# A change to a kernel

A Trainium2 kernel in raw Bass. Each change is traced through the code before it is run; then its result is given, and at the end why.

## The inputs

The reference program's inputs, by name, type and shape:

~~~text
x: float32 [64, 128, 128]
adj: float32 [64, 128, 128]
L0_gnn_w_se: float32 [3, 128]
L0_gnn_b_se: float32 [3]
L0_gnn_conv1_w: float32 [128, 128, 1]
L0_gnn_bn1_g: float32 [128]
L0_gnn_bn1_b: float32 [128]
L0_gnn_bn1_m: float32 [128]
L0_gnn_bn1_v: float32 [128]
L0_gnn_conv2_w: float32 [128, 128, 17]
L0_gnn_bn2_g: float32 [128]
L0_gnn_bn2_b: float32 [128]
L0_gnn_bn2_m: float32 [128]
L0_gnn_bn2_v: float32 [128]
L0_gnn_w_msg: float32 [128, 128]
L0_gnn_b_msg: float32 [128]
L0_gnn_w_ih: float32 [384, 256]
L0_gnn_b_ih: float32 [384]
L0_gnn_w_hh: float32 [384, 128]
L0_gnn_b_hh: float32 [384]
L1_gnn_weight: float32 [128, 128]
L1_gnn_bias: float32 [128]
~~~

## The kernel

This version passes the check below. Parts that the changes do not touch are left out, as marked.

~~~python
import concourse.bass as bass
from concourse import mybir
from contextlib import ExitStack
F32 = mybir.dt.float32
F32R = mybir.dt.float32r
ALU = mybir.AluOpType
ACT = mybir.ActivationFunctionType
AX = mybir.AxisListType
B, N, D = 64, 128, 128
GG = 4
W = GG * N
NG = B // GG
TAPS = 17
PAD = TAPS // 2
EPS = 1e-5
S = 3
MS = D + S
SR = 4 * (S + 1)
V_G1, V_B1, V_M1, V_V1, V_G2, V_B2, V_M2, V_V2, V_IR, V_IZ, V_IN, V_HR, V_HZ, V_HN = range(14)
V_SB = 14
V_MASK = V_SB + GG * S
NV = V_MASK + GG
HALF = N // 2
TE, TO = (TAPS + 1) // 2, TAPS // 2
HA = HALF + 2
PW = HALF + TE + 2
PE0, PO0 = PAD // 2, PAD // 2 + 1
def gnn_kernel(nc, x_in, adj_in, vec_in, early_in, conv_in, gate_in, late_in, out):
    ctx = ExitStack()
    with ctx:
        def sb(name, shape, dt=F32):
            return ctx.enter_context(nc.sbuf_tensor(name, shape, dt))
        def pb(name):
            return ctx.enter_context(nc.psum_tensor(name, [128, 512], F32))
        def sem(name):
            return ctx.enter_context(nc.semaphore(name))
        x_all = sb("x_all", [128, B * D])
        adj_all = sb("adj_all", [128, B * N])
        vec = sb("vec", [128, NV])
# ... lines 40 to 50 left out
        w_l1 = late[:, 0:D]
        msg_bias = late[:, D:D + W].rearrange("p (g d) -> p g d", g=GG)
        l1_bias = late[:, D + W:D + 2 * W]
        neg_half = sb("neg_half", [128, GG])
# ... lines 55 to 61 left out
        rz_b = sb("rz_b", [128, 2])
        hn_b = sb("hn_b", [128, 1])
# ... lines 64 to 70 left out
        h_hi = [sb(f"h_hi{i}", [128, W], F32R) for i in range(2)]
        h_lo = [sb(f"h_lo{i}", [128, W], F32R) for i in range(2)]
# ... lines 73 to 93 left out
        xc_hi = sb("xc_hi", [128, W], F32R)
        xc_lo = sb("xc_lo", [128, W], F32R)
        tr = sb("tr", [128, W])
        tz = sb("tz", [128, W])
        ghn = sb("ghn", [128, W])
        rh = sb("rh", [128, W])
        v = sb("v", [128, W])
        nn = sb("nn", [128, W])
        zh = sb("zh", [128, W])
        zn = sb("zn", [128, W])
        oT = sb("oT", [128, W])
        x1 = sb("x1", [128, W])
        x1b = sb("x1b", [128, W])
        st2 = sb("st2", [128, GG, 6])
        mv2 = sb("mv2", [128, GG, 2])
        ve2 = sb("ve2", [128, GG])
        rs2 = sb("rs2", [128, GG])
        hn2 = sb("hn2", [128, W])
        h2 = sb("h2", [128, W])
        uT = sb("uT", [128, W])
        ident = sb("ident", [128, 128])
        pF = pb("pF")
        pH = pb("pH")
        pAC, pB = pb("pAC"), pb("pB")
        ms_front = pF[:, 0:(GG - 1) * MS].rearrange("p (g v) -> p g v", g=GG - 1)
        ms_last = pB[:, W // 2:W // 2 + MS]
        p_turn = pH[:, 0:N]
        pR, pZ, pI, pN = pb("pR"), pb("pZ"), pb("pI"), pb("pN")
        x_loaded = [sem(f"x_loaded{i}") for i in range(2)]
        adj_loaded = [sem(f"adj_loaded{i}") for i in range(2)]
        vec_loaded, early_loaded, conv_loaded, gate_loaded, late_loaded = map(
            sem, ("vec_loaded", "early_loaded", "conv_loaded", "gate_loaded", "late_loaded"))
        stored = sem("stored")
        waits_carried = [sem(f"waits_carried_{e}") for e in ("dve", "pool")]
        half_set, var_set, bnrs_set, bna_set, bnt_set, bnb_set, rzs_set, vecs_set = map(
            sem, ("half_set", "var_set", "bnrs_set", "bna_set", "bnt_set", "bnb_set", "rzs_set", "vecs_set"))
        ident_zero, ident_set, pads_set = map(sem, ("ident_zero", "ident_set", "pads_set"))
# ... lines 131 to 139 left out
                  "lr_set"))
        dist_done, exp_set, att_set = map(sem, ("dist_done", "exp_set", "att_set"))
        msg_done, msgt_set, msg_set = map(sem, ("msg_done", "msgt_set", "msg_set"))
        nmp_done, nhi_set, nlo_set = map(sem, ("nmp_done", "nhi_set", "nlo_set"))
        convA_done, A2_set, base_set, convB_done, B2_set, even_set, conv2_done, ct_set, xchi_set, xclo_set = map(
            sem, ("convA_done", "A2_set", "base_set", "convB_done", "B2_set", "even_set", "conv2_done", "ct_set", "xchi_set", "xclo_set"))
        gates_done = sem("gates_done")
        ghn_set, tz_set, u_set, v_set, nn_set, zh_set, zn_set, oT_set = map(
            sem, ("ghn_set", "tz_set", "u_set", "v_set", "nn_set", "zh_set", "zn_set", "oT_set"))
        o_placed, x1_set, st2_set, mv2_set, ve2_set, rs2_set, hn2_set, h2_set, x1b_set = map(
            sem, ("o_placed", "x1_set", "st2_set", "mv2_set", "ve2_set", "rs2_set", "hn2_set", "h2_set", "x1b_set"))
        uT_done, uT_set, l1_done, out_set = map(sem, ("uT_done", "uT_set", "l1_done", "out_set"))
        def have(eng, s, n):
            if not isinstance(n, int) or n > 0:
                eng.wait_ge(s, n)
        def carry(eng):
            eng.sem_inc(waits_carried[eng is nc.gpsimd], 1)
        def steps(eng, step):
            for t in range(-1, 2):
                step(t, t // 2, t % 2)
            with eng.Fori(1, NG // 2 - 1) as u:
                step(2 * u, u, 0)
                step(2 * u + 1, u, 1)
            for t in range(NG - 2, NG + 1):
                step(t, t // 2, t % 2)
        def live(t, k=0):
            return not isinstance(t, int) or 0 <= t + k < NG
        def conv_part(n, whose=conv):
            return whose[:, (0, TE * D, TAPS * D)[n]:(TE * D, TAPS * D, (TAPS + TO) * D)[n]]
        def cols(g):
            return bass.ds(g * W, W)
        def graph(g, j):
            return bass.ds(g * W + j * N, N)
        def loaded(eng, pair, u, par, k):
            eng.wait_ge(pair[(par + k) % 2], 16 * (u + (par + k) // 2 + 1))
        block = ctx.enter_context(nc.Block())
        @block.sync
        def _(sp):
            sp.dma_start(x_all[:, 0:W], x_in[:, 0:W]).then_inc(x_loaded[0], 16)
            sp.dma_start(early[:], early_in).then_inc(early_loaded, 16)
            sp.dma_start(x_all[:, W:2 * W], x_in[:, W:2 * W]).then_inc(x_loaded[1], 16)
            sp.dma_start(conv[:, 0:TAPS * D], conv_in).then_inc(conv_loaded, 16)
            sp.dma_start(gate, gate_in).then_inc(gate_loaded, 16)
            def load(t, u, par):
                loaded(sp, x_loaded, u, par, 2)
                loaded(sp, adj_loaded, u, par, 2)
                sp.dma_start(x_all[:, cols(t + 4)], x_in[:, cols(t + 4)]).then_inc(x_loaded[par], 16)
                sp.dma_start(adj_all[:, cols(t + 4)], adj_in[:, cols(t + 4)]).then_inc(adj_loaded[par], 16)
            def step(t, u, par):
                if live(t, 4) and not (isinstance(t, int) and t + 4 < 2):
                    load(t, u, par)
                if live(t, -1):
                    sp.wait_ge(out_set, t)
                    sp.dma_start(out[:, cols(t - 1)], x_all[:, cols(t - 1)]).then_inc(stored, 16)
            for t in range(-2, 2):
                step(t, t // 2, t % 2)
            sp.wait_ge(gate_split, 1)
            with sp.Fori(1, NG // 2 - 2) as u:
                step(2 * u, u, 0)
                step(2 * u + 1, u, 1)
            for t in range(NG - 4, NG + 1):
                step(t, t // 2, t % 2)
            sp.wait_ge(stored, 16 * NG)
        @block.tensor
        def _(pe):
            def split_product(acc, w_hi, w_lo, m_hi, m_lo, start, stop):
                pe.matmul(acc, w_hi, m_hi, start=start, stop=False)
                pe.matmul(acc, w_hi, m_lo, start=False, stop=False)
                return pe.matmul(acc, w_lo, m_hi, start=False, stop=stop)
            def conv2_taps(par, product, lo, hi):
                taps = TO if product == 1 else TE
                acc = (pAC[:, 0:GG * HA], pB[:, 0:W // 2], pAC[:, 0:W // 2])[product]
                start, width = ((0, HA), (1, HALF), (1, HALF))[product]
                for k in range(lo, hi):
                    w = k if product == 0 or k == TO and product == 2 else (TE + k if product == 1 else TAPS + k)
                    last = split_product(acc, conv_hi[:, w * D:(w + 1) * D], conv_lo[:, w * D:(w + 1) * D],
                                         c1_hi[par][:, product, :, start + k:start + k + width],
                                         c1_lo[par][:, product, :, start + k:start + k + width],
                                         start=k == 0, stop=k == taps - 1)
                return last
            def gate_part(acc, part, which, m_hi, m_lo, start, stop):
                w = slice((3 * part + which) * D, (3 * part + which + 1) * D)
                return split_product(acc[:], gate_hi[:, w], gate_lo[:, w], m_hi[:], m_lo[:], start, stop)
            def step(t, u, par):
                a, g, d = t + 1, t, t - 1
                other = 1 - par
                def conv_a():
                    if t_is(0):
                        pe.wait_ge(conv_split, 1)
                    have(pe, c1lo_set, g + 1)
                    have(pe, ct_set, g)
                    conv2_taps(par, 0, 0, TE).then_inc(convA_done, 1)
                def conv_b():
                    if t_is(0):
                        pe.wait_ge(conv_split, 2)
                    have(pe, msgt_set, g + 1)
                    conv2_taps(par, 1, 0, TO).then_inc(convB_done, 1)
                def conv_c1():
                    if t_is(0):
                        pe.wait_ge(conv_split, 3)
                    have(pe, A2_set, g + 1)
                    conv2_taps(par, 2, 0, 4)
                def conv_c2():
                    conv2_taps(par, 2, 4, TE).then_inc(conv2_done, 1)
                def x_turn(q):
                    if t_is(-1):
                        pe.wait_ge(ident_set, 1)
                    have(pe, hn_set, q + 1)
                    have(pe, nlo_set, q)
                    for j in range(GG):
                        last = pe.transpose(pF[:, j * N:(j + 1) * N], hn[:, j * N:(j + 1) * N], ident[:])
                    last.then_inc(hT_placed, 1)
                def conv1_messages(q, p):
                    if t_is(-1):
                        pe.wait_ge(early_split, 1)
                    have(pe, hlo_set, q + 1)
                    have(pe, out_set, q - 2)
                    split_product(pH[:], early_hi[:], early_lo[:], h_hi[p][:], h_lo[p][:],
                                  True, True).then_inc(conv1_done, 1)
                    have(pe, B2_set, q)
                    for j in range(GG):
                        last = pe.matmul(ms_last if j == GG - 1 else ms_front[:, j, :],
                                         hT[p][:, j * N:(j + 1) * N], w_ms, start=True, stop=True)
                    last.then_inc(msg_done, 1)
                def rows_turn(q):
                    have(pe, pair_set, q + 1)
                    if live(t, -1):
                        have(pe, x1_set, d + 1)
                    else:
                        have(pe, c1_set, q + 1)
                    pe.transpose(p_turn, pair[:].rearrange("p s g x y v -> p (s g x y v)"), ident[:])\
                      .then_inc(turned, 1)
                def distances(q):
                    have(pe, lr_set, q + 1)
                    have(pe, msgt_set, q + 1)
                    pe.matmul(pF[:], left[:], right[:].rearrange("r g n -> r (g n)"), start=True, stop=True)\
                      .then_inc(dist_done, 1)
                def neighbour_sums(q):
                    have(pe, att_set, q + 1)
                    have(pe, msg_set, q + 1)
                    for j in range(GG):
                        last = pe.matmul(pF[:, j * N:(j + 1) * N], msg[:, j * N:(j + 1) * N],
                                         attT[:, j * N:(j + 1) * N], start=True, stop=True)
                    last.then_inc(nmp_done, 1)
                def gates_h():
                    if t_is(0):
                        pe.wait_ge(gate_split, 1)
                    have(pe, v_set, g)
                    have(pe, tz_set, g)
                    gate_part(pN, 2, 2, h_hi[par], h_lo[par], True, True)
                    gate_part(pR, 2, 0, h_hi[par], h_lo[par], True, False)
                    gate_part(pZ, 2, 1, h_hi[par], h_lo[par], True, False)
                def gates_n():
                    have(pe, nlo_set, g + 1)
                    gate_part(pR, 1, 0, n_hi[par], n_lo[par], False, False)
                    gate_part(pZ, 1, 1, n_hi[par], n_lo[par], False, False)
                    gate_part(pI, 1, 2, n_hi[par], n_lo[par], True, False)
                def gates_c():
                    have(pe, xclo_set, g + 1)
                    gate_part(pR, 0, 0, xc_hi, xc_lo, False, True)
                    gate_part(pZ, 0, 1, xc_hi, xc_lo, False, True)
                    gate_part(pI, 0, 2, xc_hi, xc_lo, False, True).then_inc(gates_done, 1)
                def o_turn():
                    have(pe, oT_set, d + 1)
                    if live(t, 1):
                        have(pe, c1_set, a + 1)
                    else:
                        have(pe, out_set, d)
                    for j in range(GG):
                        last = pe.transpose(pH[:, j * N:(j + 1) * N], oT[:, j * N:(j + 1) * N], ident[:])
                    last.then_inc(o_placed, 1)
                def adj_h2():
                    have(pe, h2_set, d + 1)
                    for j in range(GG):
                        last = pe.matmul(pH[:, j * N:(j + 1) * N], h2[:, j * N:(j + 1) * N],
                                         adj_all[:, graph(d, j)], start=True, stop=True)
                    last.then_inc(uT_done, 1)
                def layer2():
                    have(pe, uT_set, d + 1)
                    if t_is(1):
                        pe.wait_ge(late_loaded, 16)
                    for j in range(GG):
                        last = pe.matmul(pH[:, j * N:(j + 1) * N], uT[:, j * N:(j + 1) * N], w_l1,
                                         start=True, stop=True)
                    last.then_inc(l1_done, 1)
                def t_is(n):
                    return isinstance(t, int) and t == n
                front, middle, back = live(t, 1), live(t), live(t, -1)
                if t_is(-1):
                    x_turn(a)
                    conv1_messages(a, other)
# ... lines 331 to 380 left out
        def _(act):
            act.dma_start(vec[:], vec_in).then_inc(vec_loaded, 16)
            act.dma_start(adj_all[:, 0:W], adj_in[:, 0:W]).then_inc(adj_loaded[0], 16)
            act.dma_start(adj_all[:, W:2 * W], adj_in[:, W:2 * W]).then_inc(adj_loaded[1], 16)
            act.dma_start(late[:], late_in).then_inc(late_loaded, 16)
            act.wait_ge(half_set, 1)
            act.activation(warm[:], neg_half[:, 0:1], ACT.Tanh)
            def step(t, u, par):
                a, g, d = t + 1, t, t - 1
                other = 1 - par
                if live(t):
                    have(act, convA_done, g + 1)
                    have(act, base_set, g)
                    act.activation(A2[:].rearrange("p g m -> p (g m)"), pAC[:, 0:GG * HA], ACT.Identity, bias=0.0,
                                   scale=bn_a[:, 1:2]).then_inc(A2_set, 1)
                if live(t, 1):
                    have(act, hT_placed, a + 1)
                    have(act, zh_set, a - 1)
                    act.activation(hT[other][:], pF[:], ACT.Relu).then_inc(hT_set, 1)
                if live(t):
                    have(act, convB_done, g + 1)
                    have(act, even_set, g)
                    act.activation(B2[:].rearrange("p g m -> p (g m)"), pB[:, 0:W // 2], ACT.Identity, bias=0.0,
                                   scale=bn_a[:, 1:2]).then_inc(B2_set, 1)
                if live(t, 1):
                    if isinstance(t, int) and t == -1:
                        act.wait_ge(conv_loaded, 16)
                        act.activation(conv_part(0, conv_hi), conv_part(0), ACT.Copy).then_inc(conv_rounded, 1)
                        act.wait_ge(pads_set, 1)
                        act.wait_ge(vecs_set, 1)
# ... lines 411 to 415 left out
                    act.activation(c1[:, 1, :, PO0:PO0 + HALF], nodes[:, :, :, 1], ACT.Relu, bias=bn_b[:, 0:1],
                                   scale=bn_a[:, 0:1]).then_inc(c1_set, 1)
                    if isinstance(t, int) and t == -1:
                        act.activation(conv_part(1, conv_hi), conv_part(1), ACT.Copy).then_inc(conv_rounded, 1)
                    have(act, msgt_set, a + 1)
                    have(act, nmp_done, a)
                    act.activation(msg[:], msg_t[:].rearrange("p g d -> p (g d)"), ACT.Relu).then_inc(msg_set, 1)
                    if isinstance(t, int) and t == -1:
                        act.wait_ge(sum_set, 1)
                        act.activation(conv_part(2, conv_hi), conv_part(2), ACT.Copy).then_inc(conv_rounded, 1)
                        act.wait_ge(gate_loaded, 16)
                        act.activation(gate_hi[:], gate, ACT.Copy).then_inc(gate_rounded, 1)
                if live(t, 1):
                    have(act, dist_done, a + 1)
                    have(act, att_set, a)
                    act.activation(expd[:], pF[:], ACT.Exp, scale=-1.0).then_inc(exp_set, 1)
                if live(t, -1):
                    have(act, hn2_set, d + 1)
                    have(act, uT_done, d)
                    act.activation(h2[:], hn2[:], ACT.Relu).then_inc(h2_set, 1)
                if live(t, -1):
                    have(act, uT_done, d + 1)
                    have(act, l1_done, d)
                    act.activation(uT[:], pH[:], ACT.Copy).then_inc(uT_set, 1)
                if live(t):
                    have(act, gates_done, g + 1)
                    act.activation(tr[:], pR[:], ACT.Tanh, bias=rz_b[:, 0:1], scale=0.5)
                    act.activation(ghn[:], pN[:], ACT.Identity, bias=hn_b[:, 0:1], scale=0.5).then_inc(ghn_set, 1)
                    have(act, oT_set, g)
                    act.activation(tz[:], pZ[:], ACT.Tanh, bias=rz_b[:, 1:2], scale=0.5).then_inc(tz_set, 1)
                if live(t, 1):
                    have(act, nmp_done, a + 1)
                    act.activation(n_hi[other][:], pF[:], ACT.Copy).then_inc(nhi_set, 1)
                if live(t):
                    have(act, v_set, g + 1)
                    act.activation(nn[:], v[:], ACT.Tanh, bias=vec[:, V_IN:V_IN + 1], scale=1.0).then_inc(nn_set, 1)
            steps(act, step)
        @block.vector
        def _(dve):
            def conv_low(n):
                dve.wait_ge(conv_rounded, n + 1)
                dve.tensor_tensor(conv_part(n, conv_lo), conv_part(n), conv_part(n, conv_hi).bitcast(F32),
                                  ALU.subtract).then_inc(conv_split, 1)
            def normalise1(t, u, par):
                b = t + 2
                loaded(dve, x_loaded, u, par, 2)
                for j in range(GG):
                    last = dve.bn_stats(st1[:, j, :], x_all[:, graph(b, j)])
                last.then_inc(st1_set, 1)
                have(dve, st1_set, b + 1)
                carry(dve)
                for j in range(GG):
                    last = dve.bn_aggr(mv1[:, j, :], st1[:, j, :])
                last.then_inc(mv1_set, 1)
                have(dve, mv1_set, b + 1)
                dve.tensor_scalar(ve1[:], mv1[:, :, 1], EPS, None, ALU.add).then_inc(ve1_set, 1)
            def apply1(t):
                b = t + 2
                have(dve, rs1_set, b + 1)
                have(dve, hT_placed, b)
                for j in range(GG):
                    last = dve.tensor_scalar(hn[:, j * N:(j + 1) * N], x_all[:, graph(b, j)], mv1[:, j, 0:1],
                                             rs1[:, j:j + 1], ALU.subtract, ALU.mult)
                last.then_inc(hn_set, 1)
            dve.memset(neg_half[:], -0.5).then_inc(half_set, 1)
            normalise1(-2, -1, 0)
            dve.wait_ge(vec_loaded, 16)
            dve.tensor_scalar(bn_var[:, 0:1], vec[:, V_V1:V_V1 + 1], EPS, None, ALU.add)
            dve.tensor_scalar(bn_var[:, 1:2], vec[:, V_V2:V_V2 + 1], EPS, None, ALU.add).then_inc(var_set, 1)
            dve.tensor_tensor(rz_s[:], vec[:, V_IR:V_IZ + 1], vec[:, V_HR:V_HZ + 1], ALU.add).then_inc(rzs_set, 1)
            dve.wait_ge(early_loaded, 16)
            dve.tensor_copy(early_hi[:], early[:, 0:D]).then_inc(early_rounded, 1)
# ... lines 488 to 492 left out
            dve.tensor_tensor(bn_a[:, 0:1], bn_rs[:, 0:1], vec[:, V_G1:V_G1 + 1], ALU.mult)
            dve.tensor_tensor(bn_a[:, 1:2], bn_rs[:, 1:2], vec[:, V_G2:V_G2 + 1], ALU.mult).then_inc(bna_set, 1)
            dve.wait_ge(bna_set, 1)
            dve.tensor_tensor(bn_t[:, 0:1], bn_a[:, 0:1], vec[:, V_M1:V_M1 + 1], ALU.mult)
            dve.tensor_tensor(bn_t[:, 1:2], bn_a[:, 1:2], vec[:, V_M2:V_M2 + 1], ALU.mult).then_inc(bnt_set, 1)
            dve.wait_ge(bnt_set, 1)
            dve.tensor_tensor(bn_b[:, 0:1], vec[:, V_B1:V_B1 + 1], bn_t[:, 0:1], ALU.subtract)
            dve.tensor_tensor(bn_b[:, 1:2], vec[:, V_B2:V_B2 + 1], bn_t[:, 1:2], ALU.subtract)
            dve.wait_ge(rzs_set, 1)
            dve.tensor_scalar(rz_b[:], rz_s[:], 0.5, None, ALU.mult)
            dve.tensor_scalar(hn_b[:], vec[:, V_HN:V_HN + 1], 0.5, None, ALU.mult).then_inc(vecs_set, 1)
            def step(t, u, par):
                a, g, d = t + 1, t, t - 1
                other = 1 - par
                if live(t, 1):
                    have(dve, hT_set, a + 1)
                    dve.tensor_copy(h_hi[other][:], hT[other][:]).then_inc(hhi_set, 1)
                    have(dve, hhi_set, a + 1)
                    dve.tensor_tensor(h_lo[other][:], hT[other][:], h_hi[other][:].bitcast(F32), ALU.subtract)\
# ... lines 512 to 516 left out
                if live(t, 1):
# ... lines 518 to 526 left out
                    have(dve, s_set, a + 1)
                    dve.tensor_tensor(sq[:], sv[:, :, 0:S], sv[:, :, 0:S], ALU.mult).then_inc(sq_set, 1)
                    have(dve, sq_set, a + 1)
                    dve.tensor_reduce(sv[:, :, S], sq[:], AX.X, ALU.add).then_inc(sv_set, 1)
                    have(dve, sv_set, a + 1)
                    dve.tensor_copy(svx[:, :, 0, :], sv[:]).then_inc(svhi_set, 1)
                    have(dve, svhi_set, a + 1)
                    dve.tensor_tensor(svx[:, :, 1, :], sv[:], halves[:, :, 0, :], ALU.subtract).then_inc(svlo_set, 1)
                    have(dve, svlo_set, a + 1)
                    have(dve, turned, a)
# ... lines 537 to 545 left out
                        dve.wait_ge(late_loaded, 16)
                    have(dve, msg_set, a)
                    dve.tensor_tensor(msg_t[:, 0:GG - 1, :], ms_front[:, :, 0:D], msg_bias[:, 0:GG - 1, :], ALU.add)
                    dve.tensor_tensor(msg_t[:, GG - 1, :], ms_last[:, 0:D], msg_bias[:, GG - 1, :], ALU.add)\
                       .then_inc(msgt_set, 1)
                if live(t, -1):
                    have(dve, o_placed, d + 1)
                    have(dve, x1b_set, d)
                    dve.scalar_tensor_tensor(x1[:], pH[:], 0.5, x_all[:, cols(d)], ALU.mult, ALU.add)\
                       .then_inc(x1_set, 1)
                if live(t, 1):
                    have(dve, turned, a + 1)
                    have(dve, dist_done, a)
                    dve.tensor_copy(left[:], p_turn[0:GG * SR, :])
                    dve.tensor_tensor(right[:], p_turn[GG * SR:2 * GG * SR, :].unsqueeze(1)
                                      .to_broadcast([GG * SR, GG, N]),
                                      vec[GG * SR:2 * GG * SR, V_MASK:V_MASK + GG].unsqueeze(2)
                                      .to_broadcast([GG * SR, GG, N]), ALU.mult).then_inc(lr_set, 1)
                if isinstance(t, int) and t == -1:
                    conv_low(1)
                    dve.tensor_tensor(conv_part(2), conv[:, 0:TO * D], conv[:, TE * D:TAPS * D],
                                      ALU.add).then_inc(sum_set, 1)
                    conv_low(2)
                if live(t, -1):
                    have(dve, x1_set, d + 1)
                    for j in range(GG):
                        last = dve.bn_stats(st2[:, j, :], x1[:, j * N:(j + 1) * N])
                    last.then_inc(st2_set, 1)
                    have(dve, st2_set, d + 1)
                    carry(dve)
                    for j in range(GG):
                        last = dve.bn_aggr(mv2[:, j, :], st2[:, j, :])
                    last.then_inc(mv2_set, 1)
                    have(dve, mv2_set, d + 1)
                    dve.tensor_scalar(ve2[:], mv2[:, :, 1], EPS, None, ALU.add).then_inc(ve2_set, 1)
                if live(t):
                    phase = ct[:].rearrange("p (g m two) -> p g m two", g=GG, two=2)
                    have(dve, conv2_done, g + 1)
                    have(dve, even_set, g + 1)
                    dve.scalar_tensor_tensor(phase[:, :, :, 1], pAC[:, 0:W // 2].rearrange("p (g m) -> p g m", g=GG),
                                             bn_a[:, 1:2], base_ob[:], ALU.mult, ALU.add).then_inc(ct_set, 1)
                    have(dve, ct_set, g + 1)
                    have(dve, gates_done, g)
                    dve.tensor_scalar(xc_hi[:], ct[:], 0.0, None, ALU.max).then_inc(xchi_set, 1)
                    have(dve, xchi_set, g + 1)
                    dve.scalar_tensor_tensor(xc_lo[:], ct[:], 0.0, xc_hi[:].bitcast(F32), ALU.max, ALU.subtract)\
                       .then_inc(xclo_set, 1)
                if live(t, -1):
                    have(dve, rs2_set, d + 1)
                    have(dve, h2_set, d)
                    for j in range(GG):
                        last = dve.tensor_scalar(hn2[:, j * N:(j + 1) * N], x1[:, j * N:(j + 1) * N],
                                                 mv2[:, j, 0:1], rs2[:, j:j + 1], ALU.subtract, ALU.mult)
                    last.then_inc(hn2_set, 1)
                if live(t, 1):
                    loaded(dve, adj_loaded, u, par, 1)
                    have(dve, exp_set, a + 1)
                    have(dve, nmp_done, a)
                    dve.tensor_tensor(attT[:], expd[:], adj_all[:, cols(a)], ALU.mult).then_inc(att_set, 1)
                if live(t, 2):
                    apply1(t)
                if isinstance(t, int) and t == -1:
                    dve.wait_ge(gate_rounded, 1)
                    dve.tensor_tensor(gate_lo[:], gate, gate_hi[:].bitcast(F32), ALU.subtract).then_inc(gate_split, 1)
                if live(t):
                    have(dve, ghn_set, g + 1)
                    dve.scalar_tensor_tensor(rh[:], tr[:], 1.0, ghn[:], ALU.add, ALU.mult).then_inc(u_set, 1)
                    have(dve, u_set, g + 1)
                    dve.tensor_tensor(v[:], pI[:], rh[:], ALU.add).then_inc(v_set, 1)
                    have(dve, tz_set, g + 1)
                    dve.scalar_tensor_tensor(zh[:], tz[:], 1.0, hT[par][:], ALU.add, ALU.mult).then_inc(zh_set, 1)
                if live(t, 1):
                    have(dve, nhi_set, a + 1)
                    dve.tensor_tensor(n_lo[other][:], pF[:], n_hi[other][:].bitcast(F32), ALU.subtract)\
                       .then_inc(nlo_set, 1)
                if live(t):
                    have(dve, nn_set, g + 1)
                    dve.scalar_tensor_tensor(zn[:], tz[:], 1.0, nn[:], ALU.subtract, ALU.mult).then_inc(zn_set, 1)
                    have(dve, zn_set, g + 1)
                    have(dve, o_placed, g)
                    dve.tensor_tensor(oT[:], zh[:], zn[:], ALU.subtract).then_inc(oT_set, 1)
                if live(t, -1):
                    have(dve, l1_done, d + 1)
                    have(dve, x1b_set, d + 1)
                    dve.tensor_tensor(x_all[:, cols(d)], pH[:], x1b[:], ALU.add).then_inc(out_set, 1)
            steps(dve, step)
        @block.gpsimd
        def _(pool):
            pool.memset(ident[:], 0.0).then_inc(ident_zero, 1)
            pool.wait_ge(ident_zero, 1)
            pool.affine_select(out=ident[:], in_=ident[:], compare_op=ALU.not_equal, fill=1.0, base=0,
                               pattern=[[-1, 128]], channel_multiplier=1).then_inc(ident_set, 1)
            pool.memset(c1[:], 0.0).then_inc(pads_set, 1)
            pool.memset(pair[:, 0, :, :, 1, S:S + 1], 1.0)
            pool.memset(pair[:, 1, :, :, 0, S:S + 1], 1.0).then_inc(ones_set, 1)
            pool.wait_ge(half_set, 1)
            pool.wait_ge(ve1_set, 1)
            pool.tensor_tensor(rs1[:], ve1[:], neg_half[:], ALU.pow).then_inc(rs1_set, 1)
            pool.wait_ge(var_set, 1)
            pool.tensor_tensor(bn_rs[:], bn_var[:], neg_half[:, 0:2], ALU.pow).then_inc(bnrs_set, 1)
            pool.wait_ge(vecs_set, 1)
            def step(t, u, par):
                a, g, d = t + 1, t, t - 1
                other = 1 - par
                if live(t):
                    have(pool, A2_set, g + 1)
                    have(pool, ct_set, g)
                    phase = hTb[par][:].rearrange("p (g m two) -> p g m two", g=GG, two=2)
                    pool.tensor_tensor(base_e[:], phase[:, :, :, 0], A2[:, :, 0:HALF], ALU.add)
                    pool.tensor_tensor(base_o[:], phase[:, :, :, 1], A2[:, :, 1:HALF + 1], ALU.subtract)\
                        .then_inc(base_set, 1)
                    have(pool, base_set, g + 1)
                    have(pool, B2_set, g + 1)
                    have(pool, xclo_set, g)
                    evens = ct[:].rearrange("p (g m two) -> p g m two", g=GG, two=2)[:, :, :, 0]
                    pool.tensor_tensor(evens, base_e[:], B2[:], ALU.add)
                    pool.tensor_tensor(base_ob[:], base_o[:], B2[:], ALU.subtract).then_inc(even_set, 1)
                if live(t, 2):
                    have(pool, ve1_set, t + 3)
                    have(pool, hn_set, t + 2)
                    pool.tensor_tensor(rs1[:], ve1[:], neg_half[:], ALU.pow).then_inc(rs1_set, 1)
                if live(t, 1):
                    have(pool, hT_set, a + 1)
                    carry(pool)
                    pool.tensor_scalar(hTb[other][:], hT[other][:], bn_b[:, 1:2], 1.0, ALU.add, ALU.mult)\
                        .then_inc(hTb_set, 1)
                    have(pool, c1_set, a + 1)
                    pool.tensor_tensor(c1[:, 2, :, PE0:PO0 + HALF], c1[:, 0, :, PE0:PO0 + HALF],
                                       c1[:, 1, :, PE0:PO0 + HALF], ALU.add).then_inc(c1sum_set, 1)
                    have(pool, conv2_done, a - 1)
                    have(pool, c1sum_set, a + 1)
                    carry(pool)
                    pool.tensor_scalar(c1_hi[other][:], c1[:], 1.0, 0.0, ALU.mult, ALU.add).then_inc(c1hi_set, 1)
                    have(pool, c1hi_set, a + 1)
                    pool.tensor_tensor(c1_lo[other][:], c1[:], c1_hi[other][:].bitcast(F32), ALU.subtract)\
                        .then_inc(c1lo_set, 1)
                if live(t, -1):
                    have(pool, ve2_set, d + 1)
                    pool.tensor_tensor(rs2[:], ve2[:], neg_half[:], ALU.pow).then_inc(rs2_set, 1)
                    if isinstance(t, int) and t == 1:
                        pool.wait_ge(late_loaded, 16)
                    have(pool, out_set, d)
                    pool.tensor_tensor(x1b[:], x1[:], l1_bias, ALU.add).then_inc(x1b_set, 1)
            steps(pool, step)
def kernel(**inputs):
# ... lines 691 to 696 left out
    vec = np.stack([f["bn1_g"], f["bn1_b"], f["bn1_m"], f["bn1_v"], f["bn2_g"], f["bn2_b"], f["bn2_m"], f["bn2_v"],
                    *f["b_ih"].reshape(3, D), *f["b_hh"].reshape(3, D)], axis=1)
    vec = np.concatenate([vec, np.broadcast_to(np.tile(f["b_se"], GG), (128, GG * S)), mask], axis=1)
    rows = lambda b: np.broadcast_to(np.tile(b, GG), (128, W))
# ... lines 701 to 712 left out
    args = [nc.dram_tensor(k, a.shape, F32, kind="ExternalInput").ap() for k, a in arrays.items()]
    out = nc.dram_tensor("out", (N, B * D), F32, kind="ExternalOutput").ap()
# ... lines 715 to 718 left out
~~~

## The check

Each version is built for the chip and then run in the instruction-level simulator with its race detector on. The run must end, and the outputs must be finite and agree with the reference within bounds. A version can fail by a data race, a semaphore race, a deadlock, NaN or inf, wrong values, a read of memory that it has not written, or a refusal by the build. The simulator fills memory that was never written with NaN and refuses most reads of bytes that still belong to an earlier tile. The race detector takes semaphore waits and drains, with what follows from them, as order. Queue order serves between TensorE's matmuls and transposes, except in the row-tile case below; on another engine it does not order a compute instruction's write after an earlier compute instruction's read, whatever the distance. It also counts as data races, when nothing orders them, two engines on one PSUM bank and 32-partition quadrant, reads included; two matmuls from different row tiles of one tiling mode into one bank and quadrant; and two Pool instructions in which different Q7 cores both read or both write the same 16 partitions, the cores being counted from each operand's start partition. A wait on an engine's compute instruction covers its earlier compute instructions. Most reads of SBUF or PSUM bytes last written under another tensor's name are refused, padding included.

## Change 1, to the kernel above

~~~diff
--- before.py
+++ after.py
@@ -118,6 +118,7 @@
         ms_front = pF[:, 0:(GG - 1) * MS].rearrange("p (g v) -> p g v", g=GG - 1)
         ms_last = pB[:, W // 2:W // 2 + MS]
         p_turn = pH[:, 0:N]
+        pU = [pH, pF]
         pR, pZ, pI, pN = pb("pR"), pb("pZ"), pb("pI"), pb("pN")
         x_loaded = [sem(f"x_loaded{i}") for i in range(2)]
         adj_loaded = [sem(f"adj_loaded{i}") for i in range(2)]
@@ -143,9 +144,9 @@
         nmp_done, nhi_set, nlo_set = map(sem, ("nmp_done", "nhi_set", "nlo_set"))
         convA_done, A2_set, base_set, convB_done, B2_set, even_set, conv2_done, ct_set, xchi_set, xclo_set = map(
             sem, ("convA_done", "A2_set", "base_set", "convB_done", "B2_set", "even_set", "conv2_done", "ct_set", "xchi_set", "xclo_set"))
-        gates_done = sem("gates_done")
-        ghn_set, tz_set, u_set, v_set, nn_set, zh_set, zn_set, oT_set = map(
-            sem, ("ghn_set", "tz_set", "u_set", "v_set", "nn_set", "zh_set", "zn_set", "oT_set"))
+        hidden_done, gates_done = sem("hidden_done"), sem("gates_done")
+        ghn_set, tr_set, tz_set, u_set, v_set, nn_set, zh_set, zn_set, oT_set = map(
+            sem, ("ghn_set", "tr_set", "tz_set", "u_set", "v_set", "nn_set", "zh_set", "zn_set", "oT_set"))
         o_placed, x1_set, st2_set, mv2_set, ve2_set, rs2_set, hn2_set, h2_set, x1b_set = map(
             sem, ("o_placed", "x1_set", "st2_set", "mv2_set", "ve2_set", "rs2_set", "hn2_set", "h2_set", "x1b_set"))
         uT_done, uT_set, l1_done, out_set = map(sem, ("uT_done", "uT_set", "l1_done", "out_set"))
@@ -164,10 +165,16 @@
                 step(t, t // 2, t % 2)
         def live(t, k=0):
             return not isinstance(t, int) or 0 <= t + k < NG
+        def pieces(t, k=0):
+            if isinstance(t, int) and t + k == NG - 1:
+                return [(slice(0, W // 2), 0), (slice(W // 2, W), 1)]
+            return [(slice(0, W), 0)]
+        def graphs(c):
+            return range(c.start // N, c.stop // N)
         def conv_part(n, whose=conv):
             return whose[:, (0, TE * D, TAPS * D)[n]:(TE * D, TAPS * D, (TAPS + TO) * D)[n]]
-        def cols(g):
-            return bass.ds(g * W, W)
+        def cols(g, c=slice(0, W)):
+            return bass.ds(g * W + c.start, c.stop - c.start)
         def graph(g, j):
             return bass.ds(g * W + j * N, N)
         def loaded(eng, pair, u, par, k):
@@ -189,8 +196,9 @@
                 if live(t, 4) and not (isinstance(t, int) and t + 4 < 2):
                     load(t, u, par)
                 if live(t, -1):
-                    sp.wait_ge(out_set, t)
-                    sp.dma_start(out[:, cols(t - 1)], x_all[:, cols(t - 1)]).then_inc(stored, 16)
+                    for c, i in pieces(t, -1):
+                        sp.wait_ge(out_set, t + i)
+                        sp.dma_start(out[:, cols(t - 1, c)], x_all[:, cols(t - 1, c)]).then_inc(stored, 16)
             for t in range(-2, 2):
                 step(t, t // 2, t % 2)
             sp.wait_ge(gate_split, 1)
@@ -199,7 +207,7 @@
                 step(2 * u + 1, u, 1)
             for t in range(NG - 4, NG + 1):
                 step(t, t // 2, t % 2)
-            sp.wait_ge(stored, 16 * NG)
+            sp.wait_ge(stored, 16 * (NG + 1))
         @block.tensor
         def _(pe):
             def split_product(acc, w_hi, w_lo, m_hi, m_lo, start, stop):
@@ -286,7 +294,7 @@
                         pe.wait_ge(gate_split, 1)
                     have(pe, v_set, g)
                     have(pe, tz_set, g)
-                    gate_part(pN, 2, 2, h_hi[par], h_lo[par], True, True)
+                    gate_part(pN, 2, 2, h_hi[par], h_lo[par], True, True).then_inc(hidden_done, 1)
                     gate_part(pR, 2, 0, h_hi[par], h_lo[par], True, False)
                     gate_part(pZ, 2, 1, h_hi[par], h_lo[par], True, False)
                 def gates_n():
@@ -296,32 +304,35 @@
                     gate_part(pI, 1, 2, n_hi[par], n_lo[par], True, False)
                 def gates_c():
                     have(pe, xclo_set, g + 1)
-                    gate_part(pR, 0, 0, xc_hi, xc_lo, False, True)
-                    gate_part(pZ, 0, 1, xc_hi, xc_lo, False, True)
+                    gate_part(pR, 0, 0, xc_hi, xc_lo, False, True).then_inc(gates_done, 1)
+                    gate_part(pZ, 0, 1, xc_hi, xc_lo, False, True).then_inc(gates_done, 1)
                     gate_part(pI, 0, 2, xc_hi, xc_lo, False, True).then_inc(gates_done, 1)
                 def o_turn():
-                    have(pe, oT_set, d + 1)
                     if live(t, 1):
                         have(pe, c1_set, a + 1)
                     else:
                         have(pe, out_set, d)
-                    for j in range(GG):
-                        last = pe.transpose(pH[:, j * N:(j + 1) * N], oT[:, j * N:(j + 1) * N], ident[:])
-                    last.then_inc(o_placed, 1)
+                    for c, i in pieces(t, -1):
+                        have(pe, oT_set, d + 1 + i)
+                        for j in graphs(c):
+                            last = pe.transpose(pH[:, j * N:(j + 1) * N], oT[:, j * N:(j + 1) * N], ident[:])
+                        last.then_inc(o_placed, 1)
                 def adj_h2():
-                    have(pe, h2_set, d + 1)
-                    for j in range(GG):
-                        last = pe.matmul(pH[:, j * N:(j + 1) * N], h2[:, j * N:(j + 1) * N],
-                                         adj_all[:, graph(d, j)], start=True, stop=True)
-                    last.then_inc(uT_done, 1)
+                    for c, i in pieces(t, -1):
+                        have(pe, h2_set, d + 1 + i)
+                        for j in graphs(c):
+                            last = pe.matmul(pU[i][:, j * N:(j + 1) * N], h2[:, j * N:(j + 1) * N],
+                                             adj_all[:, graph(d, j)], start=True, stop=True)
+                        last.then_inc(uT_done, 1)
                 def layer2():
-                    have(pe, uT_set, d + 1)
                     if t_is(1):
                         pe.wait_ge(late_loaded, 16)
-                    for j in range(GG):
-                        last = pe.matmul(pH[:, j * N:(j + 1) * N], uT[:, j * N:(j + 1) * N], w_l1,
-                                         start=True, stop=True)
-                    last.then_inc(l1_done, 1)
+                    for c, i in pieces(t, -1):
+                        have(pe, uT_set, d + 1 + i)
+                        for j in graphs(c):
+                            last = pe.matmul(pU[i][:, j * N:(j + 1) * N], uT[:, j * N:(j + 1) * N], w_l1,
+                                             start=True, stop=True)
+                        last.then_inc(l1_done, 1)
                 def t_is(n):
                     return isinstance(t, int) and t == n
                 front, middle, back = live(t, 1), live(t), live(t, -1)
@@ -429,26 +440,33 @@
                     have(act, dist_done, a + 1)
                     have(act, att_set, a)
                     act.activation(expd[:], pF[:], ACT.Exp, scale=-1.0).then_inc(exp_set, 1)
+                if live(t):
+                    have(act, hidden_done, g + 1)
+                    act.activation(ghn[:], pN[:], ACT.Identity, bias=hn_b[:, 0:1], scale=0.5).then_inc(ghn_set, 1)
                 if live(t, -1):
-                    have(act, hn2_set, d + 1)
                     have(act, uT_done, d)
-                    act.activation(h2[:], hn2[:], ACT.Relu).then_inc(h2_set, 1)
-                if live(t, -1):
-                    have(act, uT_done, d + 1)
-                    have(act, l1_done, d)
-                    act.activation(uT[:], pH[:], ACT.Copy).then_inc(uT_set, 1)
-                if live(t):
-                    have(act, gates_done, g + 1)
-                    act.activation(tr[:], pR[:], ACT.Tanh, bias=rz_b[:, 0:1], scale=0.5)
-                    act.activation(ghn[:], pN[:], ACT.Identity, bias=hn_b[:, 0:1], scale=0.5).then_inc(ghn_set, 1)
+                    for c, i in pieces(t, -1):
+                        have(act, hn2_set, d + 1 + i)
+                        act.activation(h2[:, c], hn2[:, c], ACT.Relu).then_inc(h2_set, 1)
+                if live(t):
+                    have(act, gates_done, 3 * g + 1)
+                    act.activation(tr[:], pR[:], ACT.Tanh, bias=rz_b[:, 0:1], scale=0.5).then_inc(tr_set, 1)
+                    have(act, gates_done, 3 * g + 2)
                     have(act, oT_set, g)
                     act.activation(tz[:], pZ[:], ACT.Tanh, bias=rz_b[:, 1:2], scale=0.5).then_inc(tz_set, 1)
+                if live(t, -1):
+                    have(act, l1_done, d)
+                    for c, i in pieces(t, -1):
+                        have(act, uT_done, d + 1 + i)
+                        act.activation(uT[:, c], pU[i][:, c], ACT.Copy).then_inc(uT_set, 1)
                 if live(t, 1):
                     have(act, nmp_done, a + 1)
                     act.activation(n_hi[other][:], pF[:], ACT.Copy).then_inc(nhi_set, 1)
                 if live(t):
-                    have(act, v_set, g + 1)
-                    act.activation(nn[:], v[:], ACT.Tanh, bias=vec[:, V_IN:V_IN + 1], scale=1.0).then_inc(nn_set, 1)
+                    for c, i in pieces(t):
+                        have(act, v_set, g + 1 + i)
+                        act.activation(nn[:, c], v[:, c], ACT.Tanh, bias=vec[:, V_IN:V_IN + 1], scale=1.0)\
+                           .then_inc(nn_set, 1)
             steps(act, step)
         @block.vector
         def _(dve):
@@ -477,6 +495,19 @@
                     last = dve.tensor_scalar(hn[:, j * N:(j + 1) * N], x_all[:, graph(b, j)], mv1[:, j, 0:1],
                                              rs1[:, j:j + 1], ALU.subtract, ALU.mult)
                 last.then_inc(hn_set, 1)
+            def statistics2(c, n):
+                have(dve, x1_set, n)
+                for j in graphs(c):
+                    last = dve.bn_stats(st2[:, j, :], x1[:, j * N:(j + 1) * N])
+                last.then_inc(st2_set, 1)
+                have(dve, st2_set, n)
+                carry(dve)
+                for j in graphs(c):
+                    last = dve.bn_aggr(mv2[:, j, :], st2[:, j, :])
+                last.then_inc(mv2_set, 1)
+                have(dve, mv2_set, n)
+                j = slice(c.start // N, c.stop // N)
+                dve.tensor_scalar(ve2[:, j], mv2[:, j, 1], EPS, None, ALU.add).then_inc(ve2_set, 1)
             dve.memset(neg_half[:], -0.5).then_inc(half_set, 1)
             normalise1(-2, -1, 0)
             dve.wait_ge(vec_loaded, 16)
@@ -549,10 +580,12 @@
                     dve.tensor_tensor(msg_t[:, GG - 1, :], ms_last[:, 0:D], msg_bias[:, GG - 1, :], ALU.add)\
                        .then_inc(msgt_set, 1)
                 if live(t, -1):
-                    have(dve, o_placed, d + 1)
                     have(dve, x1b_set, d)
-                    dve.scalar_tensor_tensor(x1[:], pH[:], 0.5, x_all[:, cols(d)], ALU.mult, ALU.add)\
-                       .then_inc(x1_set, 1)
+                    for c, i in pieces(t, -1):
+                        have(dve, o_placed, d + 1 + i)
+                        dve.scalar_tensor_tensor(x1[:, c], pH[:, c], 0.5, x_all[:, cols(d, c)], ALU.mult, ALU.add)\
+                           .then_inc(x1_set, 1)
+                        statistics2(c, d + 1 + i)
                 if live(t, 1):
                     have(dve, turned, a + 1)
                     have(dve, dist_done, a)
@@ -566,18 +599,6 @@
                     dve.tensor_tensor(conv_part(2), conv[:, 0:TO * D], conv[:, TE * D:TAPS * D],
                                       ALU.add).then_inc(sum_set, 1)
                     conv_low(2)
-                if live(t, -1):
-                    have(dve, x1_set, d + 1)
-                    for j in range(GG):
-                        last = dve.bn_stats(st2[:, j, :], x1[:, j * N:(j + 1) * N])
-                    last.then_inc(st2_set, 1)
-                    have(dve, st2_set, d + 1)
-                    carry(dve)
-                    for j in range(GG):
-                        last = dve.bn_aggr(mv2[:, j, :], st2[:, j, :])
-                    last.then_inc(mv2_set, 1)
-                    have(dve, mv2_set, d + 1)
-                    dve.tensor_scalar(ve2[:], mv2[:, :, 1], EPS, None, ALU.add).then_inc(ve2_set, 1)
                 if live(t):
                     phase = ct[:].rearrange("p (g m two) -> p g m two", g=GG, two=2)
                     have(dve, conv2_done, g + 1)
@@ -585,18 +606,19 @@
                     dve.scalar_tensor_tensor(phase[:, :, :, 1], pAC[:, 0:W // 2].rearrange("p (g m) -> p g m", g=GG),
                                              bn_a[:, 1:2], base_ob[:], ALU.mult, ALU.add).then_inc(ct_set, 1)
                     have(dve, ct_set, g + 1)
-                    have(dve, gates_done, g)
+                    have(dve, gates_done, 3 * g)
                     dve.tensor_scalar(xc_hi[:], ct[:], 0.0, None, ALU.max).then_inc(xchi_set, 1)
                     have(dve, xchi_set, g + 1)
                     dve.scalar_tensor_tensor(xc_lo[:], ct[:], 0.0, xc_hi[:].bitcast(F32), ALU.max, ALU.subtract)\
                        .then_inc(xclo_set, 1)
                 if live(t, -1):
-                    have(dve, rs2_set, d + 1)
                     have(dve, h2_set, d)
-                    for j in range(GG):
-                        last = dve.tensor_scalar(hn2[:, j * N:(j + 1) * N], x1[:, j * N:(j + 1) * N],
-                                                 mv2[:, j, 0:1], rs2[:, j:j + 1], ALU.subtract, ALU.mult)
-                    last.then_inc(hn2_set, 1)
+                    for c, i in pieces(t, -1):
+                        have(dve, rs2_set, d + 1 + i)
+                        for j in graphs(c):
+                            last = dve.tensor_scalar(hn2[:, j * N:(j + 1) * N], x1[:, j * N:(j + 1) * N],
+                                                     mv2[:, j, 0:1], rs2[:, j:j + 1], ALU.subtract, ALU.mult)
+                        last.then_inc(hn2_set, 1)
                 if live(t, 1):
                     loaded(dve, adj_loaded, u, par, 1)
                     have(dve, exp_set, a + 1)
@@ -609,9 +631,12 @@
                     dve.tensor_tensor(gate_lo[:], gate, gate_hi[:].bitcast(F32), ALU.subtract).then_inc(gate_split, 1)
                 if live(t):
                     have(dve, ghn_set, g + 1)
+                    have(dve, tr_set, g + 1)
                     dve.scalar_tensor_tensor(rh[:], tr[:], 1.0, ghn[:], ALU.add, ALU.mult).then_inc(u_set, 1)
                     have(dve, u_set, g + 1)
-                    dve.tensor_tensor(v[:], pI[:], rh[:], ALU.add).then_inc(v_set, 1)
+                    have(dve, gates_done, 3 * g + 3)
+                    for c, i in pieces(t):
+                        dve.tensor_tensor(v[:, c], pI[:, c], rh[:, c], ALU.add).then_inc(v_set, 1)
                     have(dve, tz_set, g + 1)
                     dve.scalar_tensor_tensor(zh[:], tz[:], 1.0, hT[par][:], ALU.add, ALU.mult).then_inc(zh_set, 1)
                 if live(t, 1):
@@ -619,15 +644,19 @@
                     dve.tensor_tensor(n_lo[other][:], pF[:], n_hi[other][:].bitcast(F32), ALU.subtract)\
                        .then_inc(nlo_set, 1)
                 if live(t):
-                    have(dve, nn_set, g + 1)
-                    dve.scalar_tensor_tensor(zn[:], tz[:], 1.0, nn[:], ALU.subtract, ALU.mult).then_inc(zn_set, 1)
-                    have(dve, zn_set, g + 1)
                     have(dve, o_placed, g)
-                    dve.tensor_tensor(oT[:], zh[:], zn[:], ALU.subtract).then_inc(oT_set, 1)
+                    for c, i in pieces(t):
+                        have(dve, nn_set, g + 1 + i)
+                        dve.scalar_tensor_tensor(zn[:, c], tz[:, c], 1.0, nn[:, c], ALU.subtract, ALU.mult)\
+                           .then_inc(zn_set, 1)
+                        have(dve, zn_set, g + 1 + i)
+                        dve.tensor_tensor(oT[:, c], zh[:, c], zn[:, c], ALU.subtract).then_inc(oT_set, 1)
                 if live(t, -1):
-                    have(dve, l1_done, d + 1)
                     have(dve, x1b_set, d + 1)
-                    dve.tensor_tensor(x_all[:, cols(d)], pH[:], x1b[:], ALU.add).then_inc(out_set, 1)
+                    for c, i in pieces(t, -1):
+                        have(dve, l1_done, d + 1 + i)
+                        dve.tensor_tensor(x_all[:, cols(d, c)], pU[i][:, c], x1b[:, c], ALU.add)\
+                           .then_inc(out_set, 1)
             steps(dve, step)
         @block.gpsimd
         def _(pool):
@@ -680,8 +709,10 @@
                     pool.tensor_tensor(c1_lo[other][:], c1[:], c1_hi[other][:].bitcast(F32), ALU.subtract)\
                         .then_inc(c1lo_set, 1)
                 if live(t, -1):
-                    have(pool, ve2_set, d + 1)
-                    pool.tensor_tensor(rs2[:], ve2[:], neg_half[:], ALU.pow).then_inc(rs2_set, 1)
+                    for c, i in pieces(t, -1):
+                        have(pool, ve2_set, d + 1 + i)
+                        j = slice(c.start // N, c.stop // N)
+                        pool.tensor_tensor(rs2[:, j], ve2[:, j], neg_half[:, j], ALU.pow).then_inc(rs2_set, 1)
                     if isinstance(t, int) and t == 1:
                         pool.wait_ge(late_loaded, 16)
                     have(pool, out_set, d)
~~~

### Trace

1. The diff, in order.
- `pU = [pH, pF]` gives two names for existing PSUM banks.
- `hidden_done` and `tr_set` are new semaphores.
- `pieces` splits tile NG-1 = 15 into columns 0:256 (i=0) and 256:512 (i=1). `graphs` gives graphs 0,1 and 2,3. `cols` takes a slice.
- Sync: the last store becomes two; the final wait becomes `16 * (NG + 1)`.
- PE: the pN product increments `hidden_done`; `gates_c` increments `gates_done` three times; `o_turn` (pH), `adj_h2` and `layer2` (pU[i]) go by pieces.
- ACT: `ghn` moves before `h2`; `tr` and `tz` move before `uT`; h2, uT and nn go by pieces.
- DVE: `statistics2` moves next to x1; x1, hn2, v, zn, oT and the output go by pieces; the `gates_done` waits are scaled by 3.
- Pool: rs2 goes by pieces.

2. Which trips split? `steps` runs t = -1, 0, 1, then registers for 2..13, then 14, 15, 16. `pieces(t)` splits only at t=15 and `pieces(t, -1)` only at t=16, and both are Python integers. In a middle trip such as t=6, one piece (0:512, 0) remains and the waits keep their old numbers. At t=16, d=15: the waits are `d + 1 + i` = 16, 17, against producers that have made 15 increments for tiles 0..14 and then two. The counts match for oT_set, o_placed, x1_set, st2_set, mv2_set, ve2_set, rs2_set, hn2_set, h2_set, uT_done, uT_set, l1_done and out_set. `x1b_set` stays single, and its wait is 16.

3. Stores: tiles 0..14 give 15 DMAs and the last gives 2, so 17 × 16 = 272 = `16 * (NG + 1)`. Sync waits for the total only. No count is left over.

4. `gates_done`: after tile g it stands at 3g+3. ACT reads pR at 3g+1 and pZ at 3g+2; DVE reads pI at 3g+3. Is pR still written when ACT reads it? The last product on pR carries the increment 3g+1, later matmuls of `gates_c` go to pZ and pI, and these are other banks. xc_hi is rewritten after `have(dve, gates_done, 3 * g)`, all products of tile g-1. These close.

5. `ghn` now waits for `hidden_done` g+1 instead of the gates. May it overwrite ghn while DVE reads the old one? The pN product follows `have(pe, v_set, g)`, and DVE's v of g-1 comes after its wait on `u_set`, so the reader is finished. The same wait covers tr. Overwriting pN follows `have(pe, tz_set, g)`, and a wait on tz covers the earlier ghn of ACT. The new reader wait `tr_set` g+1 precedes rh, and tz waits for `oT_set` g. Closed.

6. Does the new ACT order make a cycle? ACT now needs gates_h before it issues h2, and gates_c before it issues uT. PE's calling order is in left-out lines 331 to 380, so a cycle through `adj_h2` or `layer2` cannot be read off. On DVE, `xclo_set` precedes hn2, so `gates_c` gets its input without any later back-part result. The printed lines show no cycle.

7. DVE's moved statistics: is mv2 overwritten before hn2 of the previous tile has read it? DVE's output of tile d-1 waited for `l1_done`, which follows h2, which follows `hn2_set`. The reads are therefore complete before the next x1. st2, mv2, ve2 and rs2 columns of the two pieces are disjoint. `neg_half[:, j]` is set once at the start. Pool's x1b waits in order behind `ve2_set` 17 at the last tile, which follows both x1 pieces.

8. pF in the tail: at t=16 the second pieces of `adj_h2` and `layer2` write pF columns 256:512. The last readers of pF are n_hi and n_lo of a=15, at t=14. `gates_n` at g=15 waits for `nlo_set` 16, and n_lo itself waited for `nhi_set`. So PE has waited for both readers. ACT's uT piece 0 reads pH while PE may write pF, a different bank. `layer2` piece 0 writes pH after `uT_set` 16, and piece 1 writes pF after `uT_set` 17. DVE's output piece 0 reads pH while PE writes pF. This use of two banks closes.

9. `o_turn` does not use pU. Its lines are `have(pe, oT_set, d + 1 + i)`, then `pe.transpose(pH[:, j * N:(j + 1) * N], ...)`, then `last.then_inc(o_placed, 1)`. At t=16, piece 0 writes pH columns 0:256 and raises o_placed to 16; piece 1 writes columns 256:512 and raises it to 17. DVE runs `have(dve, o_placed, d + 1 + i)`, and with i=0 that is 16, then reads `pH[:, c]` columns 0:256 into x1. Does anything hold PE's piece 1 until that read ends, or hold the read until piece 1 ends?

10. PE's side: the branch at t=16 is `have(pe, out_set, d)`, with 15, before the loop. Inside, piece 1 waits only for `oT_set` 17. DVE produced both oT pieces at t=15, before its output of tile 14 that raised out_set to 15. So both oT waits are already met when o_turn starts, and graphs 2 and 3 are transposed directly behind graphs 0 and 1. No PE wait names `x1_set` 16 between the pieces.

11. DVE's side: before the first read there is `have(dve, x1b_set, d)` with 15 and o_placed 16. Neither follows piece 1. The wait on o_placed 17 comes after the x1 read of piece 0 and its statistics. So the read of pH columns 0:256 and the transposes into pH columns 256:512 are unordered both ways.

12. Do disjoint columns save it? pH is `[128, 512]` F32, 2 KiB per partition, one bank, and both accesses cover all 128 partitions. The Trainium skill's PSUM page states that a TensorE write and a VectorE read in the same bank and quadrant collide even at disjoint columns. The check counts that as a data race. Before the change one increment followed all four transposes, so the read had no such overlap.

13. Remaining places: x1 piece 1 waits for o_placed 17. `adj_h2` piece 0 writes pH after h2_set 16, which follows hn2 piece 0. hn2 piece 0 comes after both x1 reads in DVE's order, and its wait on rs2_set 16 carries no ordering for x1 piece 1. But DVE waited for `x1_set` 17 inside `statistics2` beforehand, so that read is complete. Only the pair of step 11 stays open.

14. Weighing: counts, pF reuse and the gate split hold. The PE order in the left-out lines leaves a small chance of a deadlock. The pH pair needs no special schedule, since piece 1 is ready when piece 0 ends. The forecast is a bank conflict on pH in the last trip, between `o_turn`'s second half and x1's first half.

Verdict before the run: it fails with a data race (chance of passing: 4 in 100).

### Result

The version failed with a data race.

~~~text
PsumBankConflict: PSUM bank conflict (core 0): DVE READ(pH) and the earlier PE WRITE(pH) both use PSUM bank 1, partitions 0-31, and nothing orders them: the earlier instruction is PE instruction #2136 and engine DVE is only synchronized with PE instructions through #2134.
Prior Instruction I-1148 :  PE Matmult out=[dt.float32@pH_set+384:[[512, 128], [1, 128]]] in=[dt.float32@ident_set:[[128, 128], [1, 128]], dt.float32@oT_set+384:[[512, 128], [1, 128]]] start_tensor_calc=True stop_tensor_calc=True is_transpose=True tile_size=(128, 128) tile_position=(0, 0)  update:S[o_placed]++1
Current Instruction I-2135 : DVE TensorScalarPtr wait:S[o_placed]>=16 out=[dt.float32@x1_set:[[512, 128], [1, 256]]] in=[dt.float32@pH_set:[[512, 128], [1, 256]], 0.5, dt.float32@x_all_set+7680:[[8192, 128], [1, 256]]] op0=AluOpType.mult reverse0=False op1=AluOpType.add reverse1=False apply_transpose=False is_tensor_scalar_addr=False is_scalar_tensor_tensor=True is_tensor_tensor_scan=False negate_second_output=False  update:S[x1_set]++1
~~~

## Trying a fix

Steps 9 to 12 found this fault. PE instruction #2136 is the transpose at oT column 384, in the second piece; DVE's wait for o_placed 16 reaches only #2134, the first piece's end. Both accesses use pH, bank 1; the second piece needs the other bank.

~~~diff
--- before.py
+++ after.py
@@ -316,5 +316,5 @@
                         have(pe, oT_set, d + 1 + i)
                         for j in graphs(c):
-                            last = pe.transpose(pH[:, j * N:(j + 1) * N], oT[:, j * N:(j + 1) * N], ident[:])
+                            last = pe.transpose(pU[i][:, j * N:(j + 1) * N], oT[:, j * N:(j + 1) * N], ident[:])
                         last.then_inc(o_placed, 1)
                 def adj_h2():
@@ -584,5 +584,5 @@
                     for c, i in pieces(t, -1):
                         have(dve, o_placed, d + 1 + i)
-                        dve.scalar_tensor_tensor(x1[:, c], pH[:, c], 0.5, x_all[:, cols(d, c)], ALU.mult, ALU.add)\
+                        dve.scalar_tensor_tensor(x1[:, c], pU[i][:, c], 0.5, x_all[:, cols(d, c)], ALU.mult, ALU.add)\
                            .then_inc(x1_set, 1)
                         statistics2(c, d + 1 + i)
~~~

The last tile's second transposes go to pF, which DVE reads only after o_placed 17, so the first x1 read has pH to itself. PE's wait for nlo_set 16 covers the earlier pF readers, and h2_set 17 follows x1's pF read before adj_h2 overwrites it. No count or allocation changes. A fault later in the last trip, which the first conflict hid, is the remaining risk. Chance of passing: 91 in 100.

The patched version passed the check.

The run confirms that the two edits together end the conflict and that no later fault was hidden; the patched version was not run on a chip. The patch cures the fault: each half has its own bank, with no wait added. It gives up neither the split nor the overlap. Making the first `x1` read wait for `o_placed` 17 would also serve, but would give up that overlap.

## Why change 1 failed

Disjoint columns do not help. The deciding rule, in the check and in the Trainium skill's PSUM page, goes by bank and 32-partition quadrant, reads included. In the passing kernel one increment followed all four transposes, so x1's read came after the last of them. A chip would meet the fault too if the accesses overlap in time: the skill reports a hardware error, and that colliding readers mostly get wrong data.

The trace in hindsight. The forecast was right, and steps 9 to 12 decided it; they hold. Step 6 rested on the left-out PE calling order and could not exclude a cycle. The patched version keeps the ACT order and the splits of this change and passes, so that doubt is settled, and the counts of steps 2 to 4 hold in the simulator. Step 8's finding that pF is free in the tail is what the repair relies on.

To carry over. When a group of PE writes to one PSUM bank is split so that a reader may start after the first part, check what holds the later part off that bank until the read ends, or the read until the later part ends. Disjoint columns do not separate the engines, so the parts need different banks, different 32-partition quadrants, or a wait that orders the read and the later part.
